# A change to a kernel

A Trainium2 kernel in raw Bass. Each change is traced through the code before it is run; then its result is given, and at the end why.

## The inputs

From the reference program:

~~~python
kernel_name = 'mk_adj_resnorm_d1_adj_r2_a04717'
_drawn_inputs = setup_inputs
def setup_inputs(seed: int=0):
    np.random.seed(seed)
    _w = jnp.asarray
    def _rec_inputs():
        import jax
        import jax.numpy as jnp
        _gk = jax.random.key(seed)
        x = -0.0005207 + 1.001 * jax.random.normal(jax.random.fold_in(_gk, 1), (8192, 128), jnp.float32)
        _w = (1.0 + jnp.arange(8192, dtype=jnp.float32)) ** (-0.5)
        _w = _w / _w.mean()
        _pij = jnp.clip(0.000244141 * _w[:, None] * _w[None, :], 0.0, 1.0)
        _a = jax.random.uniform(jax.random.fold_in(_gk, 2), (8192, 8192)) < _pij
        _a = jnp.logical_or(_a, jnp.eye(8192, dtype=bool))
        _af = _a.astype(jnp.float32)
        _af = _af * jax.random.uniform(jax.random.fold_in(_gk, 3), (8192, 8192), jnp.float32, 0.05, 1)
        adj = _af
        return (x, adj)
    x, adj = _rec_inputs()
    def _L0_gnn_setup():
        import jax, jax.numpy as jnp
        import numpy as np
        N, DIM = (8192, 128)
        def _gru_cell(x, h, W_ih, W_hh, b_ih, b_hh):
            gi = x @ W_ih.T + b_ih
            gh = h @ W_hh.T + b_hh
            i_r, i_z, i_n = jnp.split(gi, 3, axis=-1)
            h_r, h_z, h_n = jnp.split(gh, 3, axis=-1)
            r = jax.nn.sigmoid(i_r + h_r)
            z = jax.nn.sigmoid(i_z + h_z)
            n = jnp.tanh(i_n + r * h_n)
            return (1.0 - z) * n + z * h
        key = jax.random.key(seed)
        ks = jax.random.split(key, 8)
        states = jax.random.normal(ks[0], (N, DIM), dtype=jnp.float32)
        adj = jax.random.uniform(ks[1], (N, N), dtype=jnp.float32)
        s = 1.0 / np.sqrt(DIM)
        W_msg = jax.random.uniform(ks[2], (DIM, DIM), minval=-s, maxval=s, dtype=jnp.float32)
        b_msg = jax.random.uniform(ks[3], (DIM,), minval=-s, maxval=s, dtype=jnp.float32)
        W_ih = jax.random.uniform(ks[4], (3 * DIM, DIM), minval=-s, maxval=s, dtype=jnp.float32)
        W_hh = jax.random.uniform(ks[5], (3 * DIM, DIM), minval=-s, maxval=s, dtype=jnp.float32)
        b_ih = jax.random.uniform(ks[6], (3 * DIM,), minval=-s, maxval=s, dtype=jnp.float32)
        b_hh = jax.random.uniform(ks[7], (3 * DIM,), minval=-s, maxval=s, dtype=jnp.float32)
        return {'states': states, 'adj': adj, 'W_msg': W_msg, 'b_msg': b_msg, 'W_ih': W_ih, 'W_hh': W_hh, 'b_ih': b_ih, 'b_hh': b_hh}
    _L0_gnn_all = _L0_gnn_setup()
    _L0_gnn_in = {k: v for k, v in _L0_gnn_all.items() if k in ('W_msg', 'b_msg', 'W_ih', 'W_hh', 'b_ih', 'b_hh')}
    del _L0_gnn_all
    return {'x': x, 'adj': adj, 'L0_gnn_W_msg': _L0_gnn_in['W_msg'], 'L0_gnn_b_msg': _L0_gnn_in['b_msg'], 'L0_gnn_W_ih': _L0_gnn_in['W_ih'], 'L0_gnn_W_hh': _L0_gnn_in['W_hh'], 'L0_gnn_b_ih': _L0_gnn_in['b_ih'], 'L0_gnn_b_hh': _L0_gnn_in['b_hh']}
def setup_inputs(seed=0):
    import zlib
    import numpy as np
    out = dict(_drawn_inputs(seed))
    spreads = {}
    factors = {'L0_gnn_b_msg': 8.0, 'L0_gnn_b_ih': 3.106, 'L0_gnn_b_hh': 4.993}
    for name, (base, spread) in spreads.items():
        noise = np.random.default_rng([zlib.crc32(name.encode()), seed]).standard_normal(out[name].shape)
        drawn = base * np.exp(spread * noise) if base else spread * noise
        out[name] = jnp.asarray(drawn.astype(out[name].dtype))
    for name, factor in factors.items():
        out[name] = (out[name] * factor).astype(out[name].dtype)
    return out
~~~

## The kernel

This version passes the check below.

~~~python
import concourse.bass as bass
from concourse import mybir
from contextlib import ExitStack
def gated_graph_layer(nc, x, adj, w_msg, b_msg, w_ih, w_hh, b_ih, b_hh, out):
    fp32 = mybir.dt.float32
    f32r = mybir.dt.float32r
    ALU = mybir.AluOpType
    ACT = mybir.ActivationFunctionType
    LANES = 32
    P = 128
    QUADS = P // LANES
    N, D = x.shape
    SPAN = N // QUADS
    BLOCKS = SPAN // LANES
    PER = 4
    SPLIT = PER - 1
    TILES = BLOCKS // PER
    ROWS = PER * P
    GROUPS = ROWS // LANES
    CHUNKS = 4
    QUARTERS = 4
    PIECES = BLOCKS // PER
    PIECES_CHUNK = PIECES // CHUNKS
    COLS = PIECES_CHUNK * PER * LANES
    RAW = 2
    RING = 4
    HALVES = 2
    CHUNK_INC = 16 * QUADS
    EPS = 1e-5
    VE_TILE = PIECES // 2
    LAG = 2
    SP_BANDS = (0, 1)
    ACT_BANDS = (2, 3)
    adj_v = adj.rearrange("(t g c) (h j) -> h t c g j", t=TILES, g=GROUPS, h=QUADS)
    x_v = x.rearrange("(h b c) d -> h c b d", h=QUADS, c=LANES)
    rows_v = x.rearrange("(t h p) d -> t p h d", h=QUADS, t=TILES)
    out_v = out.rearrange("(t h p) d -> t p h d", h=QUADS, t=TILES)
    def by_vector(s):
        return s % 2 == 1
    def ve_lows(s):
        return sum(by_vector(k) for k in range(s)) if s >= 0 else ve_lows(s + PIECES) - VE_TILE
    ctx = ExitStack()
    with ctx:
        def sb(name, shape, dt=fp32):
            return ctx.enter_context(nc.sbuf_tensor(name, shape, dt))
        def bank(name):
            return ctx.enter_context(nc.psum_tensor(name, [P, ROWS], fp32))
        def sem(name):
            return ctx.enter_context(nc.semaphore(name))
        raw = sb("raw", [P, RAW, GROUPS, COLS])
        turned = sb("turned", [P, RING, PER, ROWS])
        high = sb("high", [P, HALVES, SPLIT * ROWS], f32r)
        low = sb("low", [P, HALVES, SPLIT * ROWS], f32r)
        x_high = sb("x_high", [P, TILES, SPLIT * D], f32r)
        x_low = sb("x_low", [P, TILES, SPLIT * D], f32r)
        x_whole = sb("x_whole", [P, TILES, D])
        work = sb("work", [P, 4, ROWS])
        x_stage = raw[:, RAW // 2:, :, :].rearrange("p s g c -> p (s g c)").rearrange("p (b d) -> p b d", d=D)
        x_split = x_stage.rearrange("p (t b) d -> p t (b d)", b=PER)
        agg, mixed, half_hn, y_flat = (work[:, k, :] for k in range(4))
        tanh_z = half_hn
        y = y_flat.rearrange("p (h d) -> p h d", d=D)
        sum_a = sb("sum_a", [P, ROWS])
        msg_high = sb("msg_high", [P, ROWS], f32r)
        msg_low = sb("msg_low", [P, ROWS], f32r)
        state_high = sb("state_high", [P, ROWS], f32r)
        state_low = sb("state_low", [P, ROWS], f32r)
        rows = sb("rows", [P, QUADS, D])
        stats = sb("stats", [P, QUADS, 6])
        moments = sb("moments", [P, QUADS, 2])
        rstd = sb("rstd", [P, QUADS])
        var_eps = sb("var_eps", [P, QUADS])
        eps = sb("eps", [P, QUADS])
        waited = sb("waited", [P, 1])
        zero = sb("zero", [P, QUADS])
        minus_mean = sb("minus_mean", [P, QUADS])
        shift = sb("shift", [P, QUADS])
        minus_half = sb("minus_half", [P, QUADS])
        staged = turned[:, RING - 1, :, :].rearrange("p b (k d) -> p (b k) d", d=D)
        w_rows = staged[:, 0:7, :]
        bias_rows = staged[0:7, 7, :]
        w_msg_t = sb("w_msg_t", [P, D])
        w_high = sb("w_high", [P, 6, D], f32r)
        w_low = sb("w_low", [P, 6, D], f32r)
        ident = sb("ident", [P, P])
        bias = sb("bias", [P, 7])
        half_bias = sb("half_bias", [P, 3])
        ps_a = bank("ps_a")
        ps_b = bank("ps_b")
        ps_m = bank("ps_m")
        ps_h = bank("ps_h")
        ps_r = bank("ps_r")
        ps_z = bank("ps_z")
        ps_n = bank("ps_n")
        ps_high = bank("ps_high")
        W_IR, W_IZ, W_IN, W_HR, W_HZ, W_HN = range(6)
        B_MSG, B_IR, B_IZ, B_IN, B_HR, B_HZ, B_HN = range(7)
        raw_in = [sem(f"raw_in{k}") for k in range(RAW)]
        x_in = [sem(f"x_in{k}") for k in range(QUARTERS)]
        w_in = sem("w_in")
        x_high_done = sem("x_high_done")
        x_low_done = sem("x_low_done")
        piece_turned = sem("piece_turned")
        high_done = sem("high_done")
        low_done = sem("low_done")
        high_copied = sem("high_copied")
        ve_low_done = sem("ve_low_done")
        high_used = sem("high_used")
        piece_used = sem("piece_used")
        ident_done = sem("ident_done")
        consts_done = sem("consts_done")
        w_turned = sem("w_turned")
        w_done = sem("w_done")
        w_high_done = sem("w_high_done")
        w_low_done = sem("w_low_done")
        bias_done = sem("bias_done")
        a_copied = sem("a_copied")
        agg_done = sem("agg_done")
        rows_in = sem("rows_in")
        state_turned = sem("state_turned")
        state_high_done = sem("state_high_done")
        state_done = sem("state_done")
        msg_mm = sem("msg_mm")
        relu_done = sem("relu_done")
        msg_high_done = sem("msg_high_done")
        msg_done = sem("msg_done")
        r_mm = sem("r_mm")
        z_mm = sem("z_mm")
        n_mm = sem("n_mm")
        hn_done = sem("hn_done")
        r_done = sem("r_done")
        z_done = sem("z_done")
        gated = sem("gated")
        cand_in = sem("cand_in")
        cand_done = sem("cand_done")
        state_scaled = sem("state_scaled")
        cand_scaled = sem("cand_scaled")
        hn_mm = sem("hn_mm")
        total_done = sem("total_done")
        sum_turned = sem("sum_turned")
        stats_done = sem("stats_done")
        moments_done = sem("moments_done")
        var_done = sem("var_done")
        rstd_done = sem("rstd_done")
        mean_done = sem("mean_done")
        shift_done = sem("shift_done")
        normed = sem("normed")
        stored = sem("stored")
        block = ctx.enter_context(nc.Block())
        @block.sync
        def _(sp):
            def load_x(q):
                blocks = slice(q * BLOCKS // QUARTERS, (q + 1) * BLOCKS // QUARTERS)
                for h in (0, 2, 1, 3):
                    sp.dma_start(x_stage[LANES * h:LANES * (h + 1), blocks, :],
                                 x_v[h, :, blocks, :]).then_inc(x_in[q], 16)
            def await_split(q):
                sp.wait_ge(x_high_done, 2 * q)
                sp.wait_ge(x_low_done, q)
            def load_chunk(t, q):
                slot = q % RAW
                for h in SP_BANDS:
                    sp.dma_start(raw[LANES * h:LANES * (h + 1), slot, :, :],
                                 adj_v[h, t, :, :, q * COLS:(q + 1) * COLS]).then_inc(raw_in[slot], 16)
            def next_chunk(t, q):
                sp.wait_ge(piece_turned, PIECES * t + PIECES_CHUNK * (q - RAW + 1))
                load_chunk(t, q)
            def load_rows(t):
                if not isinstance(t, int) or t:
                    sp.wait_ge(state_turned, t)
                sp.dma_start(rows[:, :, :], rows_v[t]).then_inc(rows_in, 16)
            def store(u):
                sp.wait_ge(normed, QUADS * (u + 1))
                sp.dma_start(out_v[u], y).then_inc(stored, 16)
            def store_quad(u, h):
                sp.wait_ge(normed, QUADS * u + h + 1)
                sp.dma_start(out_v[u, :, h], y[:, h, :]).then_inc(stored, 16)
            load_x(0)
            load_chunk(0, 0)
            for q in range(1, QUARTERS):
                load_x(q)
            await_split(QUARTERS)
            load_chunk(0, 1)
            load_rows(0)
            for q in range(RAW, CHUNKS):
                next_chunk(0, q)
            for q in range(CHUNKS):
                next_chunk(1, q)
                if q == 0:
                    load_rows(1)
            with sp.Fori(2, TILES) as t:
                for q in range(CHUNKS):
                    if q == 2:
                        store(t - 2)
                    next_chunk(t, q)
                    if q == 0:
                        load_rows(t)
            store(TILES - 2)
            for h in range(QUADS):
                store_quad(TILES - 1, h)
            sp.wait_ge(stored, 16 * (TILES - 1 + QUADS))
        @block.vector
        def _(ve):
            def split_x(q):
                ve.wait_ge(x_high_done, 2 * q + 1)
                ts = slice(q * TILES // QUARTERS, (q + 1) * TILES // QUARTERS)
                nc.vector.tensor_tensor(x_low[:, ts, :], x_split[:, ts, 0:SPLIT * D], x_high[:, ts, :].bitcast(fp32),
                                        ALU.subtract).then_inc(x_low_done, 1)
            def turn(t, s, first):
                q, k = divmod(s, PIECES_CHUNK)
                if k == 0:
                    ve.wait_ge(raw_in[q % RAW], CHUNK_INC * (CHUNKS // RAW * t + q // RAW + 1))
                if first and s == RING - 1:
                    ve.wait_ge(w_turned, 1)
                if not first or s >= RING:
                    ve.wait_ge(high_used, PIECES * t + s - RING + 1)
                    ve.wait_ge(low_done, PIECES * t + s - RING + 1)
                    if by_vector(s - RING):
                        ve.wait_ge(ve_low_done, VE_TILE * t + ve_lows(s - RING + 1))
                src = raw[:, q % RAW, :, k * PER * LANES:(k + 1) * PER * LANES]
                dst = turned[:, s % RING, :, :].rearrange("p b (g c) -> p g b c", c=LANES)
                nc.vector.transpose(dst, src).then_inc(piece_turned, 1)
            def subtract_low(t, s, first):
                ve.wait_ge(high_copied, VE_TILE * t + ve_lows(s) + 1)
                if not first or s >= HALVES:
                    ve.wait_ge(piece_used, PIECES * t + s - HALVES + 1)
                nc.vector.tensor_tensor(low[:, s % HALVES, (SPLIT - 1) * ROWS:], turned[:, s % RING, SPLIT - 1, :],
                                        ps_high[:, :], ALU.subtract).then_inc(ve_low_done, 1)
            def lows(t, s, first):
                if s >= LAG:
                    if by_vector(s - LAG):
                        subtract_low(t, s - LAG, first)
                elif not first and by_vector(PIECES + s - LAG):
                    subtract_low(t - 1, PIECES + s - LAG, False)
            def early(t, s):
                if s == 15:
                    ve.wait_ge(state_high_done, t + 1)
                    nc.vector.tensor_tensor(state_low[:, :], ps_h[:, :], state_high[:, :].bitcast(fp32),
                                            ALU.subtract).then_inc(state_done, 1)
            def gru(u, s):
                if s == 3:
                    ve.wait_ge(piece_used, PIECES * (u + 1))
                    ve.wait_ge(a_copied, u + 1)
                    nc.vector.tensor_tensor(agg, ps_b[:, :], sum_a[:, :], ALU.add).then_inc(agg_done, 1)
                if s == 6:
                    ve.wait_ge(msg_high_done, u + 1)
                    nc.vector.tensor_tensor(msg_low[:, :], ps_m[:, :], msg_high[:, :].bitcast(fp32),
                                            ALU.subtract).then_inc(msg_done, 1)
                if s == 9:
                    ve.wait_ge(r_done, u + 1)
                    nc.vector.scalar_tensor_tensor(mixed, ps_r[:, :], 1.0, half_hn,
                                                   ALU.add, ALU.mult).then_inc(gated, 1)
                if s == 10:
                    ve.wait_ge(gated, u + 1)
                    ve.wait_ge(n_mm, u + 1)
                    nc.vector.tensor_tensor(mixed, ps_n[:, :], mixed, ALU.add).then_inc(cand_in, 1)
                if s == 11:
                    ve.wait_ge(z_done, u + 1)
                    nc.vector.scalar_tensor_tensor(ps_h[:, :], tanh_z, 3.0, ps_h[:, :],
                                                   ALU.add, ALU.mult).then_inc(state_scaled, 1)
                    ve.wait_ge(cand_done, u + 1)
                    nc.vector.scalar_tensor_tensor(mixed, tanh_z, 1.0, ps_n[:, :],
                                                   ALU.subtract, ALU.mult).then_inc(cand_scaled, 1)
                    ve.wait_ge(state_scaled, u + 1)
                    ve.wait_ge(cand_scaled, u + 1)
                    nc.vector.tensor_tensor(mixed, ps_h[:, :], mixed, ALU.subtract).then_inc(total_done, 1)
                if s == 14:
                    ve.wait_ge(sum_turned, u + 1)
                    for h in range(QUADS):
                        nc.vector.bn_stats(stats[:, h, :], ps_m[:, h * D:(h + 1) * D]).then_inc(stats_done, 1)
                    ve.wait_ge(stats_done, QUADS * (u + 1))
                    nc.vector.tensor_copy(waited[:, :], eps[:, 0:1])
                    for h in range(QUADS):
                        nc.vector.bn_aggr(moments[:, h, :], stats[:, h, :]).then_inc(moments_done, 1)
            nc.vector.memset(zero[:, :], 0.0).then_inc(consts_done, 1)
            nc.vector.memset(eps[:, :], 4 * EPS).then_inc(consts_done, 1)
            nc.vector.memset(minus_half[:, :], -0.5).then_inc(consts_done, 1)
            split_x(0)
            ve.wait_ge(w_done, 2)
            nc.vector.tensor_tensor(half_bias[:, 0:2], bias[:, B_IR:B_IR + 2], bias[:, B_HR:B_HR + 2],
                                    ALU.add).then_inc(bias_done, 1)
            nc.vector.tensor_copy(half_bias[:, 2:3], bias[:, B_HN:B_HN + 1]).then_inc(bias_done, 1)
            ve.wait_ge(w_high_done, 2)
            nc.vector.tensor_tensor(w_low[:, 0:3, :], ps_h[:, D:4 * D].rearrange("p (k d) -> p k d", d=D),
                                    w_high[:, 0:3, :].bitcast(fp32), ALU.subtract).then_inc(w_low_done, 1)
            nc.vector.tensor_tensor(w_low[:, 3:6, :], ps_m[:, 0:3 * D].rearrange("p (k d) -> p k d", d=D),
                                    w_high[:, 3:6, :].bitcast(fp32), ALU.subtract).then_inc(w_low_done, 1)
            ve.wait_ge(bias_done, 2)
            nc.vector.tensor_scalar(half_bias[:, :], half_bias[:, :], 0.5, None,
                                    ALU.mult).then_inc(bias_done, 1)
            for s in range(PIECES):
                turn(0, s, True)
                lows(0, s, True)
                if s < QUARTERS - 1:
                    split_x(s + 1)
                early(0, s)
            with ve.Fori(1, TILES) as t:
                for s in range(PIECES):
                    turn(t, s, False)
                    lows(t, s, False)
                    gru(t - 1, s)
                    early(t, s)
            for s in range(PIECES - LAG, PIECES):
                if by_vector(s):
                    subtract_low(TILES - 1, s, False)
            for s in range(PIECES):
                gru(TILES - 1, s)
        @block.scalar
        def _(act):
            act.dma_start(w_rows[:, 0, :], w_msg).then_inc(w_in, 16)
            act.dma_start(w_rows[:, 1:4, :], w_ih.rearrange("(k e) d -> e k d", e=P)).then_inc(w_in, 16)
            act.dma_start(w_rows[:, 4:7, :], w_hh.rearrange("(k e) d -> e k d", e=P)).then_inc(w_in, 16)
            act.dma_start(bias_rows[0:1, :], b_msg.rearrange("(k e) -> k e", k=1)).then_inc(w_in, 16)
            act.dma_start(bias_rows[1:4, :], b_ih.rearrange("(k e) -> k e", e=P)).then_inc(w_in, 16)
            act.dma_start(bias_rows[4:7, :], b_hh.rearrange("(k e) -> k e", e=P)).then_inc(w_in, 16)
            def split_x(q):
                act.wait_ge(x_in[q], 16 * QUADS)
                ts = slice(q * TILES // QUARTERS, (q + 1) * TILES // QUARTERS)
                nc.scalar.activation(x_high[:, ts, :], x_split[:, ts, 0:SPLIT * D], ACT.Copy).then_inc(x_high_done, 1)
                nc.scalar.activation(x_whole[:, ts, :], x_split[:, ts, SPLIT * D:], ACT.Copy).then_inc(x_high_done, 1)
            def load_chunk(t, q):
                slot = q % RAW
                for h in ACT_BANDS:
                    act.dma_start(raw[LANES * h:LANES * (h + 1), slot, :, :],
                                  adj_v[h, t, :, :, q * COLS:(q + 1) * COLS]).then_inc(raw_in[slot], 16)
            def next_chunk(t, s, last):
                q, k = divmod(s, PIECES_CHUNK)
                if k == PIECES_CHUNK - 1:
                    act.wait_ge(piece_turned, PIECES * t + s + 1)
                    if q + RAW < CHUNKS:
                        load_chunk(t, q + RAW)
                    elif not last:
                        load_chunk(t + 1, q + RAW - CHUNKS)
            def round_high(t, s, first):
                act.wait_ge(piece_turned, PIECES * t + s + 1)
                if not first or s >= HALVES:
                    act.wait_ge(high_used, PIECES * t + s - HALVES + 1)
                    act.wait_ge(low_done, PIECES * t + s - HALVES + 1)
                    if by_vector(s - HALVES):
                        act.wait_ge(high_copied, VE_TILE * t + ve_lows(s - HALVES + 1))
                nc.scalar.activation(high[:, s % HALVES, :],
                                     turned[:, s % RING, 0:SPLIT, :].rearrange("p b r -> p (b r)"),
                                     ACT.Copy).then_inc(high_done, 1)
                if by_vector(s):
                    act.wait_ge(high_done, PIECES * t + s + 1)
                    if not first or ve_lows(s):
                        act.wait_ge(ve_low_done, VE_TILE * t + ve_lows(s))
                    nc.scalar.activation(ps_high[:, :], high[:, s % HALVES, (SPLIT - 1) * ROWS:].bitcast(fp32),
                                         ACT.Copy).then_inc(high_copied, 1)
            def early(t, s):
                if s == 13:
                    act.wait_ge(state_turned, t + 1)
                    nc.scalar.activation(state_high[:, :], ps_h[:, :], ACT.Copy).then_inc(state_high_done, 1)
            def gru(u, s):
                if s == 2:
                    act.wait_ge(hn_mm, u + 1)
                    if not isinstance(u, int) or u:
                        act.wait_ge(cand_scaled, u)
                    nc.scalar.activation(half_hn, ps_n[:, :], ACT.Identity, bias=half_bias[:, 2:3],
                                         scale=0.5).then_inc(hn_done, 1)
                if s == 4:
                    act.wait_ge(msg_mm, u + 1)
                    nc.scalar.activation(ps_m[:, :], ps_m[:, :], ACT.Relu,
                                         bias=bias[:, B_MSG:B_MSG + 1]).then_inc(relu_done, 1)
                    act.wait_ge(relu_done, u + 1)
                    nc.scalar.activation(msg_high[:, :], ps_m[:, :], ACT.Copy).then_inc(msg_high_done, 1)
                if s == 7:
                    act.wait_ge(r_mm, u + 1)
                    nc.scalar.activation(ps_r[:, :], ps_r[:, :], ACT.Tanh, bias=half_bias[:, 0:1],
                                         scale=0.5).then_inc(r_done, 1)
                if s == 9:
                    act.wait_ge(z_mm, u + 1)
                    act.wait_ge(gated, u + 1)
                    nc.scalar.activation(tanh_z, ps_z[:, :], ACT.Tanh, bias=half_bias[:, 1:2],
                                         scale=0.5).then_inc(z_done, 1)
                    act.wait_ge(cand_in, u + 1)
                    nc.scalar.activation(ps_n[:, :], mixed, ACT.Tanh,
                                         bias=bias[:, B_IN:B_IN + 1]).then_inc(cand_done, 1)
                if s == 15:
                    act.wait_ge(shift_done, u + 1)
                    if not isinstance(u, int) or u:
                        act.wait_ge(stored, 16 * u)
                    for h in range(QUADS):
                        nc.scalar.activation(y[:, h, :], ps_m[:, h * D:(h + 1) * D], ACT.Identity,
                                             bias=shift[:, h:h + 1], scale=rstd[:, h:h + 1]).then_inc(normed, 1)
            def copy_a(t, s):
                if s == PIECES // 2 + 2:
                    act.wait_ge(piece_used, PIECES * t + PIECES // 2)
                    if not isinstance(t, int) or t:
                        act.wait_ge(agg_done, t)
                    nc.scalar.activation(sum_a[:, :], ps_a[:, :], ACT.Copy).then_inc(a_copied, 1)
            load_chunk(0, 0)
            split_x(0)
            act.wait_ge(w_turned, 1)
            nc.scalar.activation(w_high[:, 0:3, :].rearrange("p k d -> p (k d)"), ps_h[:, D:4 * D],
                                 ACT.Copy).then_inc(w_high_done, 1)
            nc.scalar.activation(w_high[:, 3:6, :].rearrange("p k d -> p (k d)"), ps_m[:, 0:3 * D],
                                 ACT.Copy).then_inc(w_high_done, 1)
            nc.scalar.activation(w_msg_t[:, :], ps_h[:, 0:D], ACT.Copy).then_inc(w_done, 1)
            nc.scalar.activation(bias[:, :], ps_m[:, 3 * D:3 * D + 7], ACT.Copy).then_inc(w_done, 1)
            for s in range(PIECES):
                next_chunk(0, s, False)
                round_high(0, s, True)
                copy_a(0, s)
                early(0, s)
                if s == PIECES - 1:
                    act.wait_ge(bias_done, 3)
                if s < QUARTERS - 1:
                    split_x(s + 1)
                if s == QUARTERS - 2:
                    act.wait_ge(x_high_done, 2 * QUARTERS)
                    act.wait_ge(x_low_done, QUARTERS)
                    load_chunk(0, 1)
            with act.Fori(1, TILES - 1) as t:
                for s in range(PIECES):
                    next_chunk(t, s, False)
                    round_high(t, s, False)
                    copy_a(t, s)
                    gru(t - 1, s)
                    early(t, s)
            for s in range(PIECES):
                next_chunk(TILES - 1, s, True)
                round_high(TILES - 1, s, False)
                copy_a(TILES - 1, s)
                gru(TILES - 2, s)
                early(TILES - 1, s)
            for s in range(PIECES):
                gru(TILES - 1, s)
        @block.gpsimd
        def _(pool):
            nc.gpsimd.memset(ident[:, :], 0.0).then_inc(ident_done, 1)
            pool.wait_ge(ident_done, 1)
            nc.gpsimd.affine_select(out=ident[:, :], in_=ident[:, :], compare_op=ALU.not_equal, fill=1.0, base=0,
                                    pattern=[[-1, P]], channel_multiplier=1).then_inc(ident_done, 1)
            def subtract_low(t, s, first):
                pool.wait_ge(high_done, PIECES * t + s + 1)
                if not first or s >= HALVES:
                    pool.wait_ge(piece_used, PIECES * t + s - HALVES + 1)
                n = (SPLIT - by_vector(s)) * ROWS
                nc.gpsimd.tensor_tensor(low[:, s % HALVES, 0:n],
                                        turned[:, s % RING, :, :].rearrange("p b r -> p (b r)")[:, 0:n],
                                        high[:, s % HALVES, 0:n].bitcast(fp32),
                                        ALU.subtract).then_inc(low_done, 1)
            def gru(u, s):
                if s == 13:
                    pool.wait_ge(moments_done, QUADS * (u + 1))
                    if not isinstance(u, int) or u:
                        pool.wait_ge(normed, QUADS * u)
                    nc.gpsimd.tensor_tensor(var_eps[:, :], moments[:, :, 1], eps[:, :],
                                            ALU.add).then_inc(var_done, 1)
                    pool.wait_ge(var_done, u + 1)
                    nc.gpsimd.tensor_tensor(rstd[:, :], var_eps[:, :], minus_half[:, :],
                                            ALU.pow).then_inc(rstd_done, 1)
                    pool.wait_ge(rstd_done, u + 1)
                    nc.gpsimd.tensor_tensor(minus_mean[:, :], zero[:, :], moments[:, :, 0],
                                            ALU.subtract).then_inc(mean_done, 1)
                    pool.wait_ge(mean_done, u + 1)
                    nc.gpsimd.tensor_tensor(shift[:, :], minus_mean[:, :], rstd[:, :],
                                            ALU.mult).then_inc(shift_done, 1)
            pool.wait_ge(consts_done, 3)
            for s in range(PIECES):
                subtract_low(0, s, True)
            with pool.Fori(1, TILES) as t:
                for s in range(PIECES):
                    subtract_low(t, s, False)
                    gru(t - 1, s)
            for s in range(PIECES):
                gru(TILES - 1, s)
        @block.tensor
        def _(pe):
            def products(t, s, first):
                ps = ps_a if s < PIECES // 2 else ps_b
                if s % (PIECES // 2) == 0 and not first:
                    if s == 0:
                        pe.wait_ge(a_copied, t)
                    else:
                        pe.wait_ge(agg_done, t)
                if first and s % QUARTERS == 0:
                    pe.wait_ge(x_high_done, 2 * (s // QUARTERS + 1))
                    pe.wait_ge(x_low_done, s // QUARTERS + 1)
                pe.wait_ge(piece_turned, PIECES * t + s + 1)
                nc.tensor.matmul(ps[:, :], x_whole[:, s, :], turned[:, s % RING, SPLIT, :],
                                 start=(s % (PIECES // 2) == 0), stop=False)
                pe.wait_ge(high_done, PIECES * t + s + 1)
                for b in range(SPLIT):
                    rhs = high[:, s % HALVES, b * ROWS:(b + 1) * ROWS]
                    nc.tensor.matmul(ps[:, :], x_low[:, s, b * D:(b + 1) * D], rhs, start=False, stop=False)
                    last = nc.tensor.matmul(ps[:, :], x_high[:, s, b * D:(b + 1) * D], rhs, start=False, stop=False)
                last.then_inc(high_used, 1)
            def low_products(t, s):
                ps = ps_a if s < PIECES // 2 else ps_b
                stop = s % (PIECES // 2) == PIECES // 2 - 1
                pe.wait_ge(low_done, PIECES * t + s + 1)
                if by_vector(s):
                    pe.wait_ge(ve_low_done, VE_TILE * t + ve_lows(s) + 1)
                for b in range(SPLIT):
                    last = nc.tensor.matmul(ps[:, :], x_high[:, s, b * D:(b + 1) * D],
                                            low[:, s % HALVES, b * ROWS:(b + 1) * ROWS],
                                            start=False, stop=stop and b == SPLIT - 1)
                last.then_inc(piece_used, 1)
            def in_halves(ps, w, high_half, low_half, start, stop):
                nc.tensor.matmul(ps[:, :], w_low[:, w, :], high_half[:, :], start=start, stop=False)
                nc.tensor.matmul(ps[:, :], w_high[:, w, :], low_half[:, :], start=False, stop=False)
                return nc.tensor.matmul(ps[:, :], w_high[:, w, :], high_half[:, :], start=False, stop=stop)
            def early(t, s):
                if s == 10:
                    pe.wait_ge(rows_in, 16 * (t + 1))
                    if not isinstance(t, int) or t:
                        pe.wait_ge(state_done, t)
                        pe.wait_ge(total_done, t)
                    for h in range(QUADS):
                        last = nc.tensor.transpose(ps_h[:, h * P:(h + 1) * P], rows[:, h, :], ident[:, :])
                    last.then_inc(state_turned, 1)
                if s == 14:
                    pe.wait_ge(state_done, t + 1)
                    if not isinstance(t, int) or t:
                        pe.wait_ge(gated, t)
                    in_halves(ps_r, W_HR, state_high, state_low, True, False)
                if s == 15:
                    if not isinstance(t, int) or t:
                        pe.wait_ge(z_done, t)
                    in_halves(ps_z, W_HZ, state_high, state_low, True, False)
            def gru(u, s):
                if s == 0:
                    if not isinstance(u, int) or u:
                        pe.wait_ge(cand_scaled, u)
                    in_halves(ps_n, W_HN, state_high, state_low, True, True).then_inc(hn_mm, 1)
                if s == 2:
                    pe.wait_ge(agg_done, u + 1)
                    if not isinstance(u, int) or u:
                        pe.wait_ge(normed, QUADS * u)
                    nc.tensor.matmul(ps_m[:, :], w_msg_t[:, :], agg, start=True, stop=True).then_inc(msg_mm, 1)
                if s == 5:
                    pe.wait_ge(msg_done, u + 1)
                    in_halves(ps_r, W_IR, msg_high, msg_low, False, True).then_inc(r_mm, 1)
                if s == 6:
                    in_halves(ps_z, W_IZ, msg_high, msg_low, False, True).then_inc(z_mm, 1)
                    pe.wait_ge(hn_done, u + 1)
                    in_halves(ps_n, W_IN, msg_high, msg_low, True, True).then_inc(n_mm, 1)
                if s == 11:
                    pe.wait_ge(total_done, u + 1)
                    for h in range(QUADS):
                        cols = slice(h * P, (h + 1) * P)
                        last = nc.tensor.transpose(ps_m[:, cols], mixed[:, cols], ident[:, :])
                    last.then_inc(sum_turned, 1)
            pe.wait_ge(ident_done, 2)
            pe.wait_ge(w_in, 16 * 6)
            for k in range(7):
                dst = ps_h[:, k * D:(k + 1) * D] if k < 4 else ps_m[:, (k - 4) * D:(k - 3) * D]
                last = nc.tensor.transpose(dst, w_rows[:, k, :], ident[:, :])
            nc.tensor.transpose(ps_m[:, 3 * D:3 * D + 7], bias_rows, ident[0:7, 0:7]).then_inc(w_turned, 1)
            for s in range(PIECES):
                products(0, s, True)
                if s:
                    low_products(0, s - 1)
                if s == 8:
                    pe.wait_ge(w_done, 2)
                    pe.wait_ge(w_high_done, 2)
                    pe.wait_ge(w_low_done, 2)
                early(0, s)
            with pe.Fori(1, TILES) as t:
                for s in range(PIECES):
                    products(t, s, False)
                    low_products(t - 1, PIECES - 1) if s == 0 else low_products(t, s - 1)
                    gru(t - 1, s)
                    early(t, s)
            low_products(TILES - 1, PIECES - 1)
            for s in range(PIECES):
                gru(TILES - 1, s)
_INS = ["x", "adj", "L0_gnn_W_msg", "L0_gnn_b_msg", "L0_gnn_W_ih", "L0_gnn_W_hh", "L0_gnn_b_ih", "L0_gnn_b_hh"]
def kernel(**inputs):
    import numpy as _np
    import concourse.bacc as _bacc
    from concourse import mybir as _mybir
    from concourse.bass_utils import run_bass_kernel_spmd as _run
    nc = _bacc.Bacc("TRN2", target_bir_lowering=False, num_devices=1)
    arrays, args = {}, []
    for name in _INS:
        a = _np.ascontiguousarray(inputs[name])
        arrays[f"in_{name}"] = a
        args.append(nc.dram_tensor(f"in_{name}", a.shape, _mybir.dt.from_np(a.dtype), kind="ExternalInput").ap())
    out = nc.dram_tensor("out", inputs["x"].shape, _mybir.dt.float32, kind="ExternalOutput").ap()
    gated_graph_layer(nc, *args, out)
    r = _run(nc, [arrays], core_ids=[0])
    return r.results[0]["out"]
~~~

## The check

Each version is built for the chip and then run in the instruction-level simulator with its race detector on. The run must end, and the outputs must be finite and agree with the reference within bounds. A version can fail by a data race, a semaphore race, a deadlock, NaN or inf, wrong values, a read of memory that it has not written, or a refusal by the build. The simulator fills memory that was never written with NaN and refuses most reads of bytes that still belong to an earlier tile.

## Change 1, to the kernel above

~~~diff
--- before.py
+++ after.py
@@ -26,6 +26,8 @@
     RING = 4
     HALVES = 2
     CHUNK_INC = 16 * QUADS
+    HALF = COLS // 2
+    FIRST_EXTRA = CHUNK_INC * CHUNKS // RAW
     EPS = 1e-5
     VE_TILE = PIECES // 2
     LAG = 2
@@ -33,8 +35,10 @@
     ACT_BANDS = (2, 3)
     adj_v = adj.rearrange("(t g c) (h j) -> h t c g j", t=TILES, g=GROUPS, h=QUADS)
     x_v = x.rearrange("(h b c) d -> h c b d", h=QUADS, c=LANES)
-    rows_v = x.rearrange("(t h p) d -> t p h d", h=QUADS, t=TILES)
-    out_v = out.rearrange("(t h p) d -> t p h d", h=QUADS, t=TILES)
+    rows_v = x.rearrange("(t p h) d -> t p h d", h=QUADS, t=TILES)
+    out_v = out.rearrange("(t p h) d -> t p h d", h=QUADS, t=TILES)
+    def x_blocks(q):
+        return slice(q * BLOCKS // QUARTERS, (q + 1) * BLOCKS // QUARTERS)
     def by_vector(s):
         return s % 2 == 1
     def ve_lows(s):
@@ -55,7 +59,7 @@
         x_low = sb("x_low", [P, TILES, SPLIT * D], f32r)
         x_whole = sb("x_whole", [P, TILES, D])
         work = sb("work", [P, 4, ROWS])
-        x_stage = raw[:, RAW // 2:, :, :].rearrange("p s g c -> p (s g c)").rearrange("p (b d) -> p b d", d=D)
+        x_stage = work[:, :, :].rearrange("p k r -> p (k r)").rearrange("p (b d) -> p b d", d=D)
         x_split = x_stage.rearrange("p (t b) d -> p t (b d)", b=PER)
         agg, mixed, half_hn, y_flat = (work[:, k, :] for k in range(4))
         tanh_z = half_hn
@@ -150,13 +154,20 @@
         @block.sync
         def _(sp):
             def load_x(q):
-                blocks = slice(q * BLOCKS // QUARTERS, (q + 1) * BLOCKS // QUARTERS)
-                for h in (0, 2, 1, 3):
-                    sp.dma_start(x_stage[LANES * h:LANES * (h + 1), blocks, :],
-                                 x_v[h, :, blocks, :]).then_inc(x_in[q], 16)
-            def await_split(q):
-                sp.wait_ge(x_high_done, 2 * q)
-                sp.wait_ge(x_low_done, q)
+                if q:
+                    sp.wait_ge(x_high_done, 2 * q)
+                    sp.wait_ge(x_low_done, q)
+                for h in SP_BANDS:
+                    sp.dma_start(x_stage[LANES * h:LANES * (h + 1), :, :],
+                                 x_v[h, :, x_blocks(q), :]).then_inc(x_in[q], 16)
+            def load_half(q, k):
+                slot = q % RAW
+                if q >= RAW:
+                    sp.wait_ge(piece_turned, PIECES_CHUNK * (q - RAW) + (k + 1) * PIECES_CHUNK // 2)
+                for h in SP_BANDS:
+                    sp.dma_start(raw[LANES * h:LANES * (h + 1), slot, :, k * HALF:(k + 1) * HALF],
+                                 adj_v[h, 0, :, :, q * COLS + k * HALF:q * COLS + (k + 1) * HALF]
+                                 ).then_inc(raw_in[slot], 16)
             def load_chunk(t, q):
                 slot = q % RAW
                 for h in SP_BANDS:
@@ -176,14 +187,20 @@
                 sp.wait_ge(normed, QUADS * u + h + 1)
                 sp.dma_start(out_v[u, :, h], y[:, h, :]).then_inc(stored, 16)
             load_x(0)
-            load_chunk(0, 0)
-            for q in range(1, QUARTERS):
+            load_half(0, 0)
+            sp.dma_start(w_rows[:, 0, :], w_msg).then_inc(w_in, 16)
+            sp.dma_start(w_rows[:, 1:4, :], w_ih.rearrange("(k e) d -> e k d", e=P)).then_inc(w_in, 16)
+            sp.dma_start(w_rows[:, 4:7, :], w_hh.rearrange("(k e) d -> e k d", e=P)).then_inc(w_in, 16)
+            sp.dma_start(bias_rows[0:1, :], b_msg.rearrange("(k e) -> k e", k=1)).then_inc(w_in, 16)
+            sp.dma_start(bias_rows[1:4, :], b_ih.rearrange("(k e) -> k e", e=P)).then_inc(w_in, 16)
+            sp.dma_start(bias_rows[4:7, :], b_hh.rearrange("(k e) -> k e", e=P)).then_inc(w_in, 16)
+            load_half(0, 1)
+            for q in range(1, CHUNKS):
                 load_x(q)
-            await_split(QUARTERS)
-            load_chunk(0, 1)
-            load_rows(0)
-            for q in range(RAW, CHUNKS):
-                next_chunk(0, q)
+                load_half(q, 0)
+                load_half(q, 1)
+                if q == 1:
+                    load_rows(0)
             for q in range(CHUNKS):
                 next_chunk(1, q)
                 if q == 0:
@@ -204,12 +221,14 @@
             def split_x(q):
                 ve.wait_ge(x_high_done, 2 * q + 1)
                 ts = slice(q * TILES // QUARTERS, (q + 1) * TILES // QUARTERS)
-                nc.vector.tensor_tensor(x_low[:, ts, :], x_split[:, ts, 0:SPLIT * D], x_high[:, ts, :].bitcast(fp32),
+                nc.vector.tensor_tensor(x_low[:, ts, :], x_split[:, :, 0:SPLIT * D], x_high[:, ts, :].bitcast(fp32),
                                         ALU.subtract).then_inc(x_low_done, 1)
             def turn(t, s, first):
                 q, k = divmod(s, PIECES_CHUNK)
-                if k == 0:
-                    ve.wait_ge(raw_in[q % RAW], CHUNK_INC * (CHUNKS // RAW * t + q // RAW + 1))
+                if first and k % (PIECES_CHUNK // 2) == 0:
+                    ve.wait_ge(raw_in[q % RAW], CHUNK_INC * (2 * (q // RAW) + k // (PIECES_CHUNK // 2) + 1))
+                elif k == 0:
+                    ve.wait_ge(raw_in[q % RAW], CHUNK_INC * (CHUNKS // RAW * t + q // RAW + 1) + FIRST_EXTRA)
                 if first and s == RING - 1:
                     ve.wait_ge(w_turned, 1)
                 if not first or s >= RING:
@@ -275,24 +294,26 @@
             nc.vector.memset(zero[:, :], 0.0).then_inc(consts_done, 1)
             nc.vector.memset(eps[:, :], 4 * EPS).then_inc(consts_done, 1)
             nc.vector.memset(minus_half[:, :], -0.5).then_inc(consts_done, 1)
-            split_x(0)
-            ve.wait_ge(w_done, 2)
-            nc.vector.tensor_tensor(half_bias[:, 0:2], bias[:, B_IR:B_IR + 2], bias[:, B_HR:B_HR + 2],
-                                    ALU.add).then_inc(bias_done, 1)
-            nc.vector.tensor_copy(half_bias[:, 2:3], bias[:, B_HN:B_HN + 1]).then_inc(bias_done, 1)
-            ve.wait_ge(w_high_done, 2)
-            nc.vector.tensor_tensor(w_low[:, 0:3, :], ps_h[:, D:4 * D].rearrange("p (k d) -> p k d", d=D),
-                                    w_high[:, 0:3, :].bitcast(fp32), ALU.subtract).then_inc(w_low_done, 1)
-            nc.vector.tensor_tensor(w_low[:, 3:6, :], ps_m[:, 0:3 * D].rearrange("p (k d) -> p k d", d=D),
-                                    w_high[:, 3:6, :].bitcast(fp32), ALU.subtract).then_inc(w_low_done, 1)
-            ve.wait_ge(bias_done, 2)
-            nc.vector.tensor_scalar(half_bias[:, :], half_bias[:, :], 0.5, None,
-                                    ALU.mult).then_inc(bias_done, 1)
-            for s in range(PIECES):
+            def prepare_weights():
+                ve.wait_ge(w_done, 2)
+                nc.vector.tensor_tensor(half_bias[:, 0:2], bias[:, B_IR:B_IR + 2], bias[:, B_HR:B_HR + 2],
+                                        ALU.add).then_inc(bias_done, 1)
+                nc.vector.tensor_copy(half_bias[:, 2:3], bias[:, B_HN:B_HN + 1]).then_inc(bias_done, 1)
+                ve.wait_ge(w_high_done, 2)
+                nc.vector.tensor_tensor(w_low[:, 0:3, :], ps_h[:, D:4 * D].rearrange("p (k d) -> p k d", d=D),
+                                        w_high[:, 0:3, :].bitcast(fp32), ALU.subtract).then_inc(w_low_done, 1)
+                nc.vector.tensor_tensor(w_low[:, 3:6, :], ps_m[:, 0:3 * D].rearrange("p (k d) -> p k d", d=D),
+                                        w_high[:, 3:6, :].bitcast(fp32), ALU.subtract).then_inc(w_low_done, 1)
+                ve.wait_ge(bias_done, 2)
+                nc.vector.tensor_scalar(half_bias[:, :], half_bias[:, :], 0.5, None,
+                                        ALU.mult).then_inc(bias_done, 1)
+            for s in range(PIECES):
+                if s % PIECES_CHUNK == 0:
+                    split_x(s // PIECES_CHUNK)
                 turn(0, s, True)
                 lows(0, s, True)
-                if s < QUARTERS - 1:
-                    split_x(s + 1)
+                if s == 2:
+                    prepare_weights()
                 early(0, s)
             with ve.Fori(1, TILES) as t:
                 for s in range(PIECES):
@@ -307,17 +328,34 @@
                 gru(TILES - 1, s)
         @block.scalar
         def _(act):
-            act.dma_start(w_rows[:, 0, :], w_msg).then_inc(w_in, 16)
-            act.dma_start(w_rows[:, 1:4, :], w_ih.rearrange("(k e) d -> e k d", e=P)).then_inc(w_in, 16)
-            act.dma_start(w_rows[:, 4:7, :], w_hh.rearrange("(k e) d -> e k d", e=P)).then_inc(w_in, 16)
-            act.dma_start(bias_rows[0:1, :], b_msg.rearrange("(k e) -> k e", k=1)).then_inc(w_in, 16)
-            act.dma_start(bias_rows[1:4, :], b_ih.rearrange("(k e) -> k e", e=P)).then_inc(w_in, 16)
-            act.dma_start(bias_rows[4:7, :], b_hh.rearrange("(k e) -> k e", e=P)).then_inc(w_in, 16)
+            def load_x(q):
+                if q:
+                    act.wait_ge(x_high_done, 2 * q)
+                    act.wait_ge(x_low_done, q)
+                for h in ACT_BANDS:
+                    act.dma_start(x_stage[LANES * h:LANES * (h + 1), :, :],
+                                  x_v[h, :, x_blocks(q), :]).then_inc(x_in[q], 16)
+            def load_half(q, k):
+                slot = q % RAW
+                if q >= RAW:
+                    act.wait_ge(piece_turned, PIECES_CHUNK * (q - RAW) + (k + 1) * PIECES_CHUNK // 2)
+                for h in ACT_BANDS:
+                    act.dma_start(raw[LANES * h:LANES * (h + 1), slot, :, k * HALF:(k + 1) * HALF],
+                                  adj_v[h, 0, :, :, q * COLS + k * HALF:q * COLS + (k + 1) * HALF]
+                                  ).then_inc(raw_in[slot], 16)
             def split_x(q):
                 act.wait_ge(x_in[q], 16 * QUADS)
                 ts = slice(q * TILES // QUARTERS, (q + 1) * TILES // QUARTERS)
-                nc.scalar.activation(x_high[:, ts, :], x_split[:, ts, 0:SPLIT * D], ACT.Copy).then_inc(x_high_done, 1)
-                nc.scalar.activation(x_whole[:, ts, :], x_split[:, ts, SPLIT * D:], ACT.Copy).then_inc(x_high_done, 1)
+                nc.scalar.activation(x_high[:, ts, :], x_split[:, :, 0:SPLIT * D], ACT.Copy).then_inc(x_high_done, 1)
+                nc.scalar.activation(x_whole[:, ts, :], x_split[:, :, SPLIT * D:], ACT.Copy).then_inc(x_high_done, 1)
+            def prepare_weights():
+                act.wait_ge(w_turned, 1)
+                nc.scalar.activation(w_high[:, 0:3, :].rearrange("p k d -> p (k d)"), ps_h[:, D:4 * D],
+                                     ACT.Copy).then_inc(w_high_done, 1)
+                nc.scalar.activation(w_high[:, 3:6, :].rearrange("p k d -> p (k d)"), ps_m[:, 0:3 * D],
+                                     ACT.Copy).then_inc(w_high_done, 1)
+                nc.scalar.activation(w_msg_t[:, :], ps_h[:, 0:D], ACT.Copy).then_inc(w_done, 1)
+                nc.scalar.activation(bias[:, :], ps_m[:, 3 * D:3 * D + 7], ACT.Copy).then_inc(w_done, 1)
             def load_chunk(t, q):
                 slot = q % RAW
                 for h in ACT_BANDS:
@@ -389,28 +427,41 @@
                     if not isinstance(t, int) or t:
                         act.wait_ge(agg_done, t)
                     nc.scalar.activation(sum_a[:, :], ps_a[:, :], ACT.Copy).then_inc(a_copied, 1)
-            load_chunk(0, 0)
+            load_x(0)
+            load_half(0, 0)
             split_x(0)
-            act.wait_ge(w_turned, 1)
-            nc.scalar.activation(w_high[:, 0:3, :].rearrange("p k d -> p (k d)"), ps_h[:, D:4 * D],
-                                 ACT.Copy).then_inc(w_high_done, 1)
-            nc.scalar.activation(w_high[:, 3:6, :].rearrange("p k d -> p (k d)"), ps_m[:, 0:3 * D],
-                                 ACT.Copy).then_inc(w_high_done, 1)
-            nc.scalar.activation(w_msg_t[:, :], ps_h[:, 0:D], ACT.Copy).then_inc(w_done, 1)
-            nc.scalar.activation(bias[:, :], ps_m[:, 3 * D:3 * D + 7], ACT.Copy).then_inc(w_done, 1)
-            for s in range(PIECES):
-                next_chunk(0, s, False)
+            load_half(0, 1)
+            load_x(1)
+            for s in range(PIECES):
                 round_high(0, s, True)
                 copy_a(0, s)
                 early(0, s)
+                if s == 1:
+                    prepare_weights()
+                    load_half(1, 0)
+                if s == 3:
+                    split_x(1)
+                    load_half(1, 1)
+                if s == 4:
+                    load_x(2)
+                if s == 5:
+                    load_half(2, 0)
+                if s == 6:
+                    split_x(2)
+                if s == 7:
+                    load_half(2, 1)
+                    load_x(3)
+                if s == 8:
+                    load_half(3, 0)
+                if s == 10:
+                    load_half(3, 1)
+                if s == 11:
+                    split_x(3)
+                if s == 13:
+                    load_chunk(1, 0)
                 if s == PIECES - 1:
                     act.wait_ge(bias_done, 3)
-                if s < QUARTERS - 1:
-                    split_x(s + 1)
-                if s == QUARTERS - 2:
-                    act.wait_ge(x_high_done, 2 * QUARTERS)
-                    act.wait_ge(x_low_done, QUARTERS)
-                    load_chunk(0, 1)
+                    load_chunk(1, 1)
             with act.Fori(1, TILES - 1) as t:
                 for s in range(PIECES):
                     next_chunk(t, s, False)
@@ -509,7 +560,8 @@
                         pe.wait_ge(state_done, t)
                         pe.wait_ge(total_done, t)
                     for h in range(QUADS):
-                        last = nc.tensor.transpose(ps_h[:, h * P:(h + 1) * P], rows[:, h, :], ident[:, :])
+                        cols = ps_h[:, :].rearrange("d (p h) -> d h p", h=QUADS)[:, h, :]
+                        last = nc.tensor.transpose(cols, rows[:, h, :], ident[:, :])
                     last.then_inc(state_turned, 1)
                 if s == 14:
                     pe.wait_ge(state_done, t + 1)
@@ -540,8 +592,8 @@
                 if s == 11:
                     pe.wait_ge(total_done, u + 1)
                     for h in range(QUADS):
-                        cols = slice(h * P, (h + 1) * P)
-                        last = nc.tensor.transpose(ps_m[:, cols], mixed[:, cols], ident[:, :])
+                        cols = mixed.rearrange("d (p h) -> d h p", h=QUADS)[:, h, :]
+                        last = nc.tensor.transpose(ps_m[:, h * P:(h + 1) * P], cols, ident[:, :])
                     last.then_inc(sum_turned, 1)
             pe.wait_ge(ident_done, 2)
             pe.wait_ge(w_in, 16 * 6)
~~~

### Trace

1. Hunks in order.
- Constants: `HALF` = 256 columns, `FIRST_EXTRA` = 64*4//2 = 128.
- `rows_v`/`out_v`: tile rows become p*4+h. `x_blocks(q)` is added.
- `x_stage` moves from raw slot 1 (64 blocks) to `work` (16 blocks).
- SP: `load_x` covers bands 0 and 1 only and waits for the previous split. `load_half` is new, signalling `raw_in[slot]`. Weight DMAs move to SP. `await_split` goes.
- Vector: `split_x` indexes the whole stage; `turn` has new `raw_in` thresholds; `prepare_weights` moves to s=2.
- Scalar: `load_x`, `load_half` and `prepare_weights` are added, and tile 0 gets a hand schedule.
- PE: state transposes write stepped columns of `ps_h`; sum transposes read stepped columns of `mixed`.

2. Shapes. N=8192, TILES=16, BLOCKS=64, COLS=512. `work` holds 4*512=2048 elements, which is 16 blocks of 128, and `x_blocks(q)` is 16 blocks. `x_split` is [128,4,512], so `x_split[:, :, 0:SPLIT * D]` is [128,4,384] and matches `x_high[:, ts, :]` with 4 tiles. `raw`'s half slice is 16 by 256 per lane, matching `adj_v`'s g and j slices. No space is added.

3. Is the smaller stage overwritten too early? Both issuers wait `x_high_done` >= 2q and `x_low_done` >= q. That covers both Copy reads and the subtraction of quarter q-1, so the refill is ordered. `x_in[q]` receives two DMAs from each issuer, 4*16 = 64 = `16 * QUADS`, with one semaphore per quarter and only the full total awaited. Sound.

4. Does `work` as agg/mixed/half_hn/y collide with the stage? The first later write is `half_hn` at gru(0,2), behind `hn_mm` >= 1. PE raises that after products(0,12), which waited `x_high_done` >= 8 and `x_low_done` >= 4. `agg` is written behind `piece_used` >= 16, which has the same ancestry. Ordered.

5. Raw counts by total. Tile 0 slot 0 gets halves (0,0), (0,1), (2,0), (2,1). Each is four DMAs (two SP, two ACT) of 16, so 64 per half and 256 in all. For t=1, q=0 the threshold is 64*3+128 = 320 = 256+64, right. For t=15, q=2 it is 64*32+128 = 2176 = 256+15*128, right. Totals agree.

6. Is the intermediate threshold met only by the right half? At s=0 the vector engine runs `ve.wait_ge(raw_in[q % RAW], CHUNK_INC * (2 * (q // RAW) + k // (PIECES_CHUNK // 2) + 1))`, which is `raw_in[0]` >= 64. The increments meant are two SP and two ACT DMAs of (0,0). SP issues `load_half(0, 0)`, six weight DMAs and `load_half(0, 1)`, with no wait among them. For q < RAW the line `if q >= RAW:` skips the piece wait. So SP's (0,1) is in flight beside ACT's (0,0) on the same semaphore. If SP's four DMAs land first, the count is 64 while bands 2 and 3 of (0,0) are missing.

7. Does another wait close that? The vector engine waits `x_high_done` >= 1 first, hence `x_in[0]` = 64. ACT issues load_x(0) ahead of its (0,0), and SP likewise, but x landing says nothing of (0,0). The Trainium skill's DMA page says completion is not FIFO per issuing engine, and that two in-flight DMAs sharing a semaphore let a wait pass before the earlier one has fully landed. Nothing closes it: the wait at 64 can be met by different increments, and the transpose would then read unlanded bytes of `raw`.

8. Later trips. (2,0) is issued at `piece_turned` >= 2, while the vector wait for 128 at s=2 may still be pending on (0,1). SP can reach (2,0) once load_x(2) is allowed, `x_low_done` >= 2, which the vector engine raises at s=4, so that wait has already passed. But (2,0) and (2,1) then overlap: SP issues (2,1) at `piece_turned` >= 4, and the wait at s=8 is for 192, which increments of (2,1) can help meet. Slot 1 repeats it with (1,0), (1,1) and the wait for 64 at s=4. In the earlier code each chunk's reload waited for pieces turned after its full count, so no such mix existed.

9. Deadlock in the hand schedule? ACT's load_x(1) needs vector split_x(0), which needs ACT's split_x(0), already past. Vector prepare at s=2 needs ACT's prepare at s=1, which needs `w_turned`; PE raises that after SP's six weight DMAs and `ident_done`. turn(0,3) waits the same. ACT split_x(1) at s=3 precedes vector split_x(1) at s=4. ACT half (1,1) at s=3 precedes turn(0,6). ACT's load_x(3) at s=7 needs `x_low_done` >= 3 from vector s=8, whose earlier steps need at most high_copied of piece 5, done at ACT s=5. split_x(3) at s=11 precedes vector s=12. No cycle.

10. Removed `next_chunk(0, s)` waits. (3,0) waits 4+2 = 6 pieces, (3,1) waits 8. `load_chunk(1,0)` at s=13 follows round_high(0,13), which waited `piece_turned` >= 14, past chunk 2's 12. `load_chunk(1,1)` follows 16. SP's next_chunk(1,0) waits 12. These overwrites are ordered.

11. Weights. `w_rows` sits in turned slot 3, and turn(0,3) waits `w_turned`. `ps_h` and `ps_m` are read by both prepares before PE's s=10 transposes, because PE waits `w_done`, `w_high_done` and `w_low_done` at s=8. `w_in` is awaited only at its full 96.

12. Permuted rows. State block h holds rows p*4+h and is written to `ps_h` columns p*4+h, the natural order of `agg`. The sum transposes gather the same columns and `out_v` stores p*4+h. fp32 transposes with step 4 stay in one bank; the skill's pairing hazard concerns 1- and 2-byte elements. Nothing accumulates on `ps_h`. Values agree.

13. Weighing. Shapes, totals, schedule and permutation hold. The one fault is the shared `raw_in` semaphore with two halves in flight and a wait at the partial count, met at the first turn on slot 0. The unordered read of `raw` is its consequence. The forecast is a semaphore race, with a data race report as the nearest alternative.

Verdict before the run: it fails with a semaphore race (chance of passing: 6 in 100).

### Result

The version failed with a semaphore race.

~~~text
SemaphoreRace: DVE (I-203) waits for semaphore $100 raw_in0 >= 64, which can be met by SP (I-54) (incremented it to 16), Activation (I-527) (incremented it to 32), SP (I-55) (incremented it to 48), Activation (I-528) (incremented it to 64) and also by Activation (I-532) (incremented it to 80), SP (I-62) (incremented it to 96), Activation (I-533) (incremented it to 112), SP (I-63) (incremented it to 128): on hardware the wait may pass after either.
~~~

## Trying a fix

Step 6 found this: at s=0 the wait `raw_in0 >= 64` is meant for half (0,0), SP I-54, I-55 and Activation I-527, I-528; half (0,1), SP I-62, I-63 and Activation I-532, I-533, shares the count. Step 8's later halves need the same separate semaphores.

~~~diff
--- before.py
+++ after.py
@@ -28,5 +28,4 @@
     CHUNK_INC = 16 * QUADS
     HALF = COLS // 2
-    FIRST_EXTRA = CHUNK_INC * CHUNKS // RAW
     EPS = 1e-5
     VE_TILE = PIECES // 2
@@ -101,4 +100,5 @@
         B_MSG, B_IR, B_IZ, B_IN, B_HR, B_HZ, B_HN = range(7)
         raw_in = [sem(f"raw_in{k}") for k in range(RAW)]
+        second_in = [sem(f"second_in{k}") for k in range(RAW)]
         x_in = [sem(f"x_in{k}") for k in range(QUARTERS)]
         w_in = sem("w_in")
@@ -168,5 +168,5 @@
                     sp.dma_start(raw[LANES * h:LANES * (h + 1), slot, :, k * HALF:(k + 1) * HALF],
                                  adj_v[h, 0, :, :, q * COLS + k * HALF:q * COLS + (k + 1) * HALF]
-                                 ).then_inc(raw_in[slot], 16)
+                                 ).then_inc((raw_in, second_in)[k][slot], 16)
             def load_chunk(t, q):
                 slot = q % RAW
@@ -226,8 +226,8 @@
             def turn(t, s, first):
                 q, k = divmod(s, PIECES_CHUNK)
-                if first and k % (PIECES_CHUNK // 2) == 0:
-                    ve.wait_ge(raw_in[q % RAW], CHUNK_INC * (2 * (q // RAW) + k // (PIECES_CHUNK // 2) + 1))
-                elif k == 0:
-                    ve.wait_ge(raw_in[q % RAW], CHUNK_INC * (CHUNKS // RAW * t + q // RAW + 1) + FIRST_EXTRA)
+                if k == 0:
+                    ve.wait_ge(raw_in[q % RAW], CHUNK_INC * (CHUNKS // RAW * t + q // RAW + 1))
+                elif first and k == PIECES_CHUNK // 2:
+                    ve.wait_ge(second_in[q % RAW], CHUNK_INC * (q // RAW + 1))
                 if first and s == RING - 1:
                     ve.wait_ge(w_turned, 1)
@@ -343,5 +343,5 @@
                     act.dma_start(raw[LANES * h:LANES * (h + 1), slot, :, k * HALF:(k + 1) * HALF],
                                   adj_v[h, 0, :, :, q * COLS + k * HALF:q * COLS + (k + 1) * HALF]
-                                  ).then_inc(raw_in[slot], 16)
+                                  ).then_inc((raw_in, second_in)[k][slot], 16)
             def split_x(q):
                 act.wait_ge(x_in[q], 16 * QUADS)
~~~

Each half-load group now has a count of its own; the next group on that semaphore follows a `piece_turned` wait, hence the vector wait. `raw_in` receives 128 per slot in tile 0, so tile 1 starts at 192 and `FIRST_EXTRA` goes. `second_in` is awaited at 64 and 128. Two semaphores and no memory are added. The remaining risk is a fault that the first report hid, in the stage reuse, the hand schedule or the stepped transposes. Chance of passing: 89 in 100.

The patched version passed the check.

The run confirms that separate counts for first and second halves clear the report, and that `raw_in` needs no `FIRST_EXTRA`; no chip ran the patched version. This cures the fault: both halves may still be in flight together, but neither count can stand in for the other. The change keeps its split loads and overlap and costs two semaphores. Slot 1 and chunks 2 and 3 are mended too, though not tested apart.

## Why change 1 failed

The rule comes from the message and the Trainium skill's DMA page: with two DMAs in flight on one semaphore, a wait can pass before the earlier one has fully landed. Before the change, each chunk's reload waited on `piece_turned`, past the wait for that slot's full count. With change 1 a chip could transpose bytes of `raw` before half (0,0) has landed in them; this was not run on a chip.

The trace in hindsight. The forecast was right. Steps 6 and 7 decided it. Step 9's bound holds: vector s=7 runs `subtract_low` for piece 5, and the other waits of `turn(0, 7, True)`, such as `low_done` >= 4 and, for piece 3, `ve_low_done` >= 2, concern earlier pieces, so `high_copied` of piece 5 is the latest ACT work that the steps before vector s=8 need. The vector engine's `split_x(2)` at s=8 itself waits for ACT's `split_x(2)` at s=6, which still comes before `load_x(3)` at ACT s=7. The patched version settles the doubts of steps 3, 4 and 9 to 12 for the simulator, since it keeps that code. In step 8, (2,0) and (2,1) may still be in flight together there, but they no longer share a semaphore.

To carry over. When one load is cut into parts that signal the same semaphore, check that each later part's increments are ordered after the wait for the earlier part, or after the increments which that wait counts; a correct total does not make a partial count safe.
